# A change to a kernel

A Trainium2 kernel in raw Bass. Each change is traced through the code before it is run; then its result is given, and at the end why.

## The inputs

The reference program's inputs, by name, type and shape:

~~~text
x: float32 [8, 256, 256]
ctx_1024: float32 [8, 77, 256]
mask_Bx1xSxS2_ff1: float32 [8, 1, 256, 77]
g_xattn: float32 [1]
g_ffn: float32 [1]
L0_xattn_wq_w: float32 [256, 256]
L0_xattn_wq_b: float32 [256]
L0_xattn_wk_w: float32 [256, 256]
L0_xattn_wk_b: float32 [256]
L0_xattn_wv_w: float32 [256, 256]
L0_xattn_wv_b: float32 [256]
L0_xattn_wo_w: float32 [256, 256]
L0_xattn_wo_b: float32 [256]
L0_ffn_router_w: float32 [256, 4]
L0_ffn_router_b: float32 [4]
L0_ffn_w1: float32 [4, 256, 1024]
L0_ffn_w3: float32 [4, 256, 1024]
L0_ffn_w2: float32 [4, 1024, 256]
~~~

## The kernel

This version passes the check below. Parts that the changes do not touch are left out, as marked.

~~~python
from contextlib import ExitStack
import numpy as np
import concourse.bass as bass
from concourse import mybir
from concourse.alu_op_type import AluOpType as ALU
ACT = mybir.ActivationFunctionType
F32 = mybir.dt.float32
F32R = mybir.dt.float32r
BF16 = mybir.dt.bfloat16
I32 = mybir.dt.int32
U32 = mybir.dt.uint32
AX = mybir.AxisListType
P = 128
B, SQ, D = 8, 256, 256
SK = 77
H, DH = 16, 16
E, F, TOP = 4, 1024, 2
T = B * SQ
NT = T // P
QT = SQ // P
DC = D // P
HG = H // DC
HR = HG // 2
RT = HR * DH
GK = HG * SK
BK = 4 * SK
NC = -(-GK // P)
# ... lines 28 to 39 stand in the diff
TH = TILE // P
HALF = TILE // 2
FULLS = T * TOP // TILE
HALVES = E - 1
SLOTS = FULLS + HALVES
CAP = T + TILE
GROUPED_ROWS = E * CAP + (E - 1) * TILE
ROW = D + 8
STEPS = T // TILE
# ... lines 49 to 52 left out
RW = 64
FULL = [GB * SQ * TOP * (g + 1) // TILE - E + 1 for g in range(NG - 1)]
TAKEN = [0] + FULL + [FULLS, SLOTS]
EARLY = len(FULL)
# ... lines 57 to 60 left out
TURNS = [(i, c) for i in range(GN) for c in range(DC)]
PIECES = [TURNS[j:j + 3] for j in range(0, len(TURNS), 3)]
# ... lines 63 to 76 stand in the diff
    slot = np.arange(SLOTS)
    two = np.arange(2 * E)
# ... lines 79 to 92 stand in the diff
        def sem(name):
            return keep.enter_context(nc.semaphore(name))
        xall = sb("xall", [P, NT, D])
# ... lines 96 to 107 stand in the diff
        slot_no, slot_row = (line[:, 2 * E * E + STEPS + i * SLOTS:2 * E * E + STEPS + (i + 1) * SLOTS] for i in range(2))
        tail = line[:, 2 * E * E + STEPS + 2 * SLOTS:]
# ... lines 110 to 116 left out
        shared = sb("shared", [P, B * H * VH])
        ctxT = sb("ctxT", [P, DC, B * SK])
        tokens = sb("tokens", [P, NT, 4], I32)
        earlier = sb("earlier", [P, P], BF16)
# ... lines 121 to 141 left out
        one_row = sb("one_row", [P, P])
# ... lines 143 to 160 left out
        owner_no = sb("owner_no", [P, SLOTS])
        start_no = sb("start_no", [P, SLOTS])
        rows_out = shared[:, 0:2 * GN * ROW].rearrange("p (a t n) -> p a t n", a=2, t=GN)
        xn2T = ctxT[:].rearrange("p c n -> p (c n)")[:, 0:DC * GN * P].rearrange("p (j n) -> p j n", n=P)
# ... lines 165 to 177 stand in the diff
        rstd1 = sb("rstd1", [P, NT])
        mean_off = sb("mean_off", [P, NT])
        lowest = sb("lowest", [P, NS, HG])
        rden = sb("rden", [P, HG])
        ctxn = sb("ctxn", [P, 2, QT, H, DH])
        ctxnT = sb("ctxnT", [P, DC, SQ])
        meta = sb("meta", [P, 2, TH, ROW - D])
        att = ExitStack()
        kT = sb("kT", [P, DC, B * SK], stack=att)
# ... lines 187 to 203 stand in the diff
        xt_hi = sb("xt_hi", [P, 2, DC, TILE], F32R)
        xt_lo = sb("xt_lo", [P, 2, DC, TILE], F32R)
        act_g = sb("act_g", [P, 2, TILE])
        w2_hi = sb("w2_hi", [P, 2, 2, D], F32R)
# ... lines 208 to 210 left out
        y_out = sb("y_out", [P, 2, TH, D])
        inner = sb("inner", [P, NB, P])
# ... lines 213 to 242 stand in the diff
        exp_done, turned, turned_copied = sem("exp_done"), sem("turned"), sem("turned_copied")
        av_done, rden_done, ctx_done = sem("av_done"), sem("rden_done"), sem("ctx_done")
        wo_done, x2_done = sem("wo_done"), sem("x2_done")
        stat2_step, aggr2_step, stat2_done = sem("stat2_step"), sem("aggr2_step"), sem("stat2_done")
        rstd2_step, off2_done, norm2_done = sem("rstd2_step"), sem("off2_done"), sem("norm2_done")
        x2T_done, x2T_copied = sem("x2T_done"), sem("x2T_copied")
        lg_done, lg_copied = sem("lg_done"), sem("lg_copied")
        route_set, rt_step = sem("route_set"), sem("rt_step")
# ... lines 251 to 255 left out
        def wide(ap, n):
            return ap.unsqueeze(1).to_broadcast([ap.shape[0], n, ap.shape[1]])
# ... lines 258 to 269 left out
        def variance2(dve, k):
# ... lines 271 to 273 left out
            for i in range(GN):
                st = dve.bn_aggr(mv2[:, i], stats2[:, i])
            st.then_inc(aggr2_step, 1)
            dve.wait_ge(aggr2_step, k + 1)
            dve.tensor_scalar(vareps2[:], mv2[:, :, 1], EPS, None, ALU.add).then_inc(stat2_done, 1)
        def deviation2(pool, k):
# ... lines 280 to 282 left out
            pool.tensor_tensor(mean_off2[:], mv2[:, :, 0], rstd2[:], ALU.mult).then_inc(rstd2_step, 1)
            pool.wait_ge(rstd2_step, 2 * k + 2)
            pool.tensor_scalar(mean_off2[:], mean_off2[:], -1.0, 0.0, ALU.mult, ALU.add).then_inc(off2_done, 1)
        def norm2(act, k, some):
            act.wait_ge(off2_done, k + 1)
            if k > 1:
                act.wait_ge(scattered[k % 2], 16 * TOP * GN * (k // 2))
            for i in some:
                act.activation(rows_out[:, k % 2, i, 0:D], token_tile(GN * k + i), ACT.Identity,
                               bias=mean_off2[:, i:i + 1], scale=rstd2[:, i:i + 1]).then_inc(norm2_done, 1)
        def turn2(pe, k, j, bank=ps_route):
# ... lines 294 to 298 left out
            for o, (i, c) in enumerate(PIECES[j]):
                mm = pe.transpose(bank[:, o * P:(o + 1) * P], rows_out[:, k % 2, i, c * P:(c + 1) * P], ident)
# ... lines 301 to 307 left out
        def route_product(pe, k, bank=ps_route, tiles=range(GN)):
            pe.wait_ge(x2T_copied, len(PIECES) * (k + 1))
            for i in tiles:
                for c in range(DC):
                    mm = pe.matmul(bank[:, i * RW:(i + 1) * RW], xn2T[:, DC * i + c], rws[:, c, :],
# ... lines 313 to 365 left out
        def gates(pool, k):
            r = ROUTE * k
            pool.wait_ge(inverted, k + 1)
            pool.tensor_scalar(share[:, :, 0], total[:], tanh_g[:, 1:2], 0.0, ALU.mult, ALU.add).then_inc(rt_step, 1)
            pool.wait_ge(rt_step, r + 14)
            pool.tensor_tensor(share[:, :, 1], share[:, :, 0], behind[:], ALU.mult).then_inc(rt_step, 1)
            pool.wait_ge(rt_step, r + 15)
            pool.tensor_tensor(each[:], pick[:], share[:].unsqueeze(3).to_broadcast([P, GN, TOP, E]), ALU.mult).then_inc(rt_step, 1)
        def fill(pool, k):
            pool.wait_ge(rt_step, ROUTE * k + 16)
            if k > 1:
                pool.wait_ge(scattered[k % 2], 16 * TOP * GN * (k // 2))
            pool.tensor_tensor(rows_out[:, k % 2, :, D:D + E], each[:, :, 0], each[:, :, 1], ALU.add).then_inc(rt_step, 1)
            pool.tensor_copy(rows_out[:, k % 2, :, D + E:].bitcast(I32), tokens[:, GN * k:GN * (k + 1)]).then_inc(rt_step, 1)
        def rank(pe, k):
            pe.wait_ge(rt_step, ROUTE * k + 7)
            pe.wait_ge(lg_copied, k + 1)
# ... lines 383 to 389 stand in the diff
                      start=True, stop=False, skip_group_check=True)
            pe.matmul(ps_route[:, 0:GN * E], earlier[:], picks, start=False, stop=False, skip_group_check=True)
            for j in range(1, GN):
                pe.matmul(ps_route[:, j * E:GN * E], ones[:], picks[:, 0:(GN - j) * E], start=False, stop=False, skip_group_check=True)
            for j in range(GN):
                mm = pe.matmul(ps_route[:, GN * E:(GN + 1) * E], ones[:], picks[:, j * E:(j + 1) * E],
                               start=False, stop=(j == GN - 1), skip_group_check=True)
            mm.then_inc(rank_done, 1)
# ... lines 398 to 597 left out
        def unit_weights(e, f):
            return w13[:, bass.ds(e, 1), :, f * P:(f + 1) * P].rearrange("p o c n -> p (o c) n")
        def pair_w2(e, q):
# ... lines 601 to 606 stand in the diff
                def matrix(w):
                    return w.rearrange("(c p) n -> p c n", p=P)
                def load_x(i):
                    b0, b1 = X_PARTS[i]
                    sp.dma_start(xall[:, b0 * QT:b1 * QT, :], x[b0:b1].rearrange("b (t p) d -> p (b t) d", p=P)).then_inc(ld_x[i], 16)
                sp.dma_start(wks[:], matrix(wk)).then_inc(ld_wk, 16)
                for h in range(2):
                    mine = slice(h * BK, (h + 1) * BK)
                    sp.dma_start(ctxT[:, :, mine], matrix(ctx_t)[:, :, mine]).then_inc(ld_ctx[h], 16)
                load_x(0)
                sp.dma_start(wvs[:], matrix(wv)).then_inc(ld_wv, 16)
                load_x(1)
                sp.dma_start(wqs[:], matrix(wq)).then_inc(ld_wq, 16)
# ... lines 620 to 628 stand in the diff
                    sp.dma_start(w2s[:, e], matrix(w2[e])).then_inc(ld_w2, 16)
                sp.dma_start(grouped.rearrange("(k r) n -> k r n", r=TILE), pad_in.unsqueeze(0).to_broadcast([GROUPED_ROWS // TILE, TILE, ROW])).then_inc(padded, 16)
                sp.dma_start(out[T:T + TILE, :], pad_in[:, 0:D]).then_inc(out_begun, 16)
# ... lines 632 to 638 stand in the diff
                        sp.dma_start(xg[:, s], grouped[bass.ds(r, TILE), 0:D].rearrange("(t p) n -> p t n", p=P)).then_inc(x_in[s], 16)
                    sp.wait_ge(x2_done, b + 1)
                    sp.dma_start(out[b * SQ:(b + 1) * SQ, :].rearrange("(t p) d -> p t d", p=P), xall[:, b * QT:(b + 1) * QT, :]).then_inc(out_begun, 16)
                def load_x(s):
                    sp.wait_ge(x_turned, s - 1)
                    if s in TAKEN:
                        i = TAKEN.index(s)
                        sp.wait_ge(handed, HANDED[i])
# ... lines 647 to 663 left out
            def _(act):
                act.dma_start(small[:], small_in).then_inc(ld_small, 16)
                with nc.allow_non_contiguous_dma(reason="biases laid along the partitions"):
# ... lines 667 to 673 stand in the diff
                    if after_first(b):
                        act.wait_ge(xT_done, b)
                    for t in range(QT):
                        act.activation(xn[:, t], xall[:, bass.ds(b * QT + t, 1), :].rearrange("p o d -> p (o d)"), ACT.Identity,
                                       bias=mean_off[:, bass.ds(b * QT + t, 1)], scale=rstd1[:, bass.ds(b * QT + t, 1)]).then_inc(norm_done, 1)
                norm(0)
                act.wait_ge(ld_columns, 16)
# ... lines 681 to 708 left out
                def body(b, first=False, last=False):
# ... lines 710 to 736 left out
                    else:
                        exponent(b, 2, first)
                        if not first:
# ... lines 740 to 745 stand in the diff
                        probT_copy(b, 2, first)
                    exponent(b + 1, 0, False)
                def ending(b):
# ... lines 749 to 755 left out
                    turned2_copy(act, k, 0, ps_scores[0][:, 0])
# ... lines 757 to 766 stand in the diff
                act.wait_ge(mean_off_done, len(X_PARTS))
                for b in range(2, B - 1):
                    body(b)
                body(B - 1, last=True)
                ending(B - 1)
                def weights_hi(v, e, f):
                    if not (isinstance(v, int) and v < NB):
                        act.wait_ge(up_done, v - NB + 1)
                    act.copy(w_hi[:, f % NB], unit_weights(e, f)).then_inc(w_hi_done, 1)
# ... lines 776 to 794 left out
                def scale(s, a, e):
# ... lines 796 to 809 left out
                def slot(s, a):
                    first, last, n = is_slot(s, 0), is_slot(s, SLOTS - 1), tiles_of(s) * P
# ... lines 812 to 885 left out
                act.activation(column_in[:, 0], half[:, 0:DC], ACT.Silu)
                run_slots(slot, short)
            @block.gpsimd
# ... lines 889 to 900 stand in the diff
                    pool.tensor_tensor(rstd1[:, t0:t1], vareps1[:, t0:t1], half[:, t0:t1], ALU.pow).then_inc(rstd_done, 1)
                def keys(b, g):
                    if after_first(b):
                        pool.wait_ge(scores_done, 2 * (NS * (b - 1) + QT * (g + 1)))
                    pool.tensor_tensor(kblock[:, g], wide(kT[:, g, bass.ds(b * SK, SK)], HR),
                                       head_rows.unsqueeze(2).to_broadcast([P, HR, SK]), ALU.mult).then_inc(kblock_done, 1)
                def bias_add(b):
                    pool.wait_ge(norm_done, 2 * b + 2)
                    pool.tensor_tensor(xall[:, bass.ds(b * QT, QT), :], xall[:, bass.ds(b * QT, QT), :], wide(bos, QT),
                                       ALU.add).then_inc(biased, 1)
# ... lines 911 to 914 left out
                def body(b, first=False, last=False):
# ... lines 916 to 933 left out
                    if b == 1:
# ... lines 935 to 947 stand in the diff
                        else:
                            bias_add(b + 1)
                            scatter(pool, FINAL[b], COPIES[0:2])
# ... lines 951 to 973 stand in the diff
                body(B - 1, last=True)
# ... lines 975 to 1019 left out
            def _(dve):
                def sums(i, t0, t1):
                    dve.wait_ge(ld_x[i], 16)
                    for t in range(t0, t1):
                        dve.bn_stats(stats1[:, t], xall[:, t]).then_inc(stat_step, 1)
                def variance_of_x(i):
                    t0, t1 = (QT * b for b in X_PARTS[i])
# ... lines 1027 to 1031 left out
                def off_mean(i):
                    t0, t1 = (QT * b for b in X_PARTS[i])
# ... lines 1034 to 1042 left out
                def mask_scores(b, s, first):
                    n = NS * b + s
                    dve.wait_ge(scores_done, 2 * (n + 1))
                    if not first:
                        dve.wait_ge(exp_done, n + 1 - NS)
                    mask_tile = maskt[:, bass.ds(b * QT + s % QT, 1), :].unsqueeze(2).to_broadcast([P, 2, HG // 2, SK])
                    dve.tensor_tensor(score[:, s].rearrange("p (a h) k -> p a h k", a=2),
                                      ps_scores[s % 2][:, :, 0:BK].rearrange("p a (h k) -> p a h k", k=SK),
                                      mask_tile, ALU.mult).then_inc(masked, 1)
                def sink_zeros(b, s):
                    dve.wait_ge(masked, NS * b + s + 1)
                    dve.scalar_tensor_tensor(out=score[:, s], in0=score[:, s], scalar=0.0, in1=score[:, s],
                                             op0=ALU.is_equal, op1=ALU.add).then_inc(soft_step, 1)
                def find_lowest(b, s):
                    dve.wait_ge(soft_step, NS * b + s + 1)
                    dve.tensor_reduce(lowest[:, s], score[:, s], AX.X, ALU.min).then_inc(lowest_found, 1)
                def divide(b, s, first):
# ... lines 1060 to 1063 left out
                    dve.reciprocal(rden[:], ps_av[:, s // QT, :, DH]).then_inc(rden_done, 1)
                def context(b, s):
# ... lines 1066 to 1070 left out
                    dve.tensor_tensor(ctxn[:, b % 2, t, g * HG:(g + 1) * HG, :], ps_av[:, g, :, 0:DH],
                                      rden[:].unsqueeze(2).to_broadcast([P, HG, DH]), ALU.mult).then_inc(ctx_done, 1)
# ... lines 1073 to 1085 stand in the diff
                        if isinstance(b, int) and b == 1:
                            if s < 2:
                                sums(2, NT - 4 + 2 * s, NT - 2 + 2 * s)
                            elif s == 2:
# ... lines 1090 to 1126 left out
                            lag(dve, FOLLOW[b])
                for i in range(2):
# ... lines 1129 to 1167 stand in the diff
                body(1)
                dve.memset(taken, 0.0).then_inc(route_set, 1)
# ... lines 1170 to 1196 left out
                def slot(s, a):
                    last, n = is_slot(s, SLOTS - 1), tiles_of(s) * P
# ... lines 1199 to 1296 left out
            def _(pe):
                def turn_x(b):
# ... lines 1299 to 1304 stand in the diff
                        for t in range(QT):
                            mm = pe.transpose(ps_misc[:, c * SQ + t * P:c * SQ + (t + 1) * P], xn[:, t, c * P:(c + 1) * P], ident)
                    mm.then_inc(xT_done, 1)
                def project_q(b):
                    pe.wait_ge(xT_copied, b + 1)
                    for g in range(DC):
                        for c in range(DC):
# ... lines 1312 to 1325 stand in the diff
                        pe.wait_ge(q_copied, 2 * b + 2)
                    if t == 0:
                        pe.wait_ge(kblock_done, 2 * b + g + 1)
                    if not (first and s < 2):
                        pe.wait_ge(masked, NS * b + s - 1)
                    for i in range(2):
                        mine = slice(i * RT, (i + 1) * RT)
                        pe.matmul(ps_scores[s % 2][:, i, 0:BK], qT[mine, g, t * P:(t + 1) * P],
                                  kblock[mine, g].rearrange("p h k -> p (h k)"), start=True, stop=True).then_inc(scores_done, 1)
                def turn_p(b, s, first):
# ... lines 1336 to 1339 left out
                    for c in range(NC - 1):
                        mm = pe.transpose(ps_probT[:, c * P:(c + 1) * P], prob[:, s % 2, c * P:(c + 1) * P], ident)
                    mm.then_inc(turned, 1)
                def turn_p_end(b, s, first):
# ... lines 1344 to 1346 left out
                    pe.transpose(ps_probT4[0:ROWS[4], :], prob[:, s % 2, 4 * P:4 * P + ROWS[4]], ident).then_inc(turned, 1)
                def attend(b, s, first):
                    n = NS * b + s
# ... lines 1350 to 1359 stand in the diff
                    pe.wait_ge(ctx_done, NS * (b + 1))
                    if last:
                        pe.wait_ge(x2_done, b)
                    else:
                        pe.wait_ge(q_copied, 2 * (b + 3))
                    for g in range(DC):
                        for t in range(QT):
                            mm = pe.transpose(ps_misc[:, g * SQ + t * P:g * SQ + (t + 1) * P],
                                              ctxn[:, b % 2, t, g * HG:(g + 1) * HG, :].rearrange("p h n -> p (h n)"), ident)
                    mm.then_inc(ctxT_done, 1)
                def project_o(b):
                    pe.wait_ge(ctxT_copied, b + 1)
                    for t in range(QT):
                        for g in range(DC):
# ... lines 1374 to 1379 stand in the diff
                        if b - 1 not in BEGIN:
# ... lines 1381 to 1386 left out
                    if not first and not last:
                        turn_x(b + 1)
                    if not first:
                        attend(b - 1, 3, False)
# ... lines 1391 to 1397 stand in the diff
                    if b not in FOLLOW:
# ... lines 1399 to 1410 left out
                    if b in BEGIN and not last:
                        turn2(pe, BEGIN[b], 0)
                        pe.wait_ge(x2T_copied, len(PIECES) * BEGIN[b] + 1)
                    turn_p_end(b, 1, first)
# ... lines 1415 to 1420 stand in the diff
                        project_o(b - 1)
                    if b in BEGIN and not last:
# ... lines 1423 to 1431 left out
                    if last:
                        pe.wait_ge(masked, NS * B)
                        turn2(pe, BEGIN[b], 0, ps_scores[0][:, 0])
                    attend(b, 2, first)
                    if b in BEGIN and not last:
# ... lines 1437 to 1443 stand in the diff
                        if g == 0:
                            pe.wait_ge(ld_ctx[h], 16)
                        for c in range(DC):
                            mm = pe.matmul(ps_scores[g][:, h, 0:4 * SK], wks[:, c, g * P:(g + 1) * P], ctxT[:, c, h * 4 * SK:(h + 1) * 4 * SK],
                                           start=(c == 0), stop=(c == DC - 1))
# ... lines 1449 to 1487 stand in the diff
                    body(b)
                body(B - 1, last=True)
# ... lines 1490 to 1494 left out
                def turn_in(s, a):
# ... lines 1496 to 1498 left out
                    for c in range(DC):
                        for t in range(tiles_of(s)):
                            mm = pe.transpose(ps_x[:, c, t * P:(t + 1) * P], xg[:, a, t, c * P:(c + 1) * P], ident)
                    mm.then_inc(x_turned, 1)
                def up(u, f, a, n):
# ... lines 1504 to 1507 left out
                    for m in range(2):
                        for c in range(DC):
                            wh, wl = (w[:, f % NB, m * DC + c] for w in (w_hi, w_lo))
                            for lhs, rhs in ((wh, xt_hi), (wh, xt_lo), (wl, xt_hi)):
                                mm = pe.matmul(ps_gu[f % NB][:, m, 0:n], lhs, rhs[:, a, c, 0:n], start=(k == 0), stop=(k % (3 * DC) == 3 * DC - 1),
# ... lines 1513 to 1515 left out
                def down(s, f, a):
# ... lines 1517 to 1523 left out
                    for t in range(tiles_of(s)):
                        hh, hl = (h[:, f % NB, t * P:(t + 1) * P] for h in (hid_hi, hid_lo))
                        wh, wl = (w[:, f // 2 % 2, f % 2] for w in (w2_hi, w2_lo))
                        for i, (lhs, w) in enumerate(((hh, wh), (hh, wl), (hl, wh))):
                            mm = pe.matmul(ps_y[a][:, t], lhs, w, start=(f == 0 and t == 0 and i == 0),
# ... lines 1529 to 1605 left out
def kernel(**inputs):
# ... lines 1607 to 1609 left out
    arrays, args = {}, []
# ... lines 1611 to 1618 stand in the diff
        args.append(nc.dram_tensor(f"in_{name}", a.shape, mybir.dt.from_np(a.dtype), kind="ExternalInput").ap())
    result = nc.dram_tensor("out_x", (T + TILE, D), F32, kind="ExternalOutput").ap()
    grouped = nc.dram_tensor("grouped", (GROUPED_ROWS, ROW), F32, kind="Internal").ap()
    flamingo_block(nc, *args, result, grouped)
    r = run_bass_kernel_spmd(nc, [arrays], core_ids=[0])
    return r.results[0]["out_x"][0:T].reshape(B, SQ, D)
~~~

## The check

Each version is built for the chip and then run in the instruction-level simulator with its race detector on. The run must end, and the outputs must be finite and agree with the reference within bounds. A version can fail by a data race, a semaphore race, a deadlock, NaN or inf, wrong values, a read of memory that it has not written, or a refusal by the build. The simulator fills memory that was never written with NaN and refuses most reads of bytes that still belong to an earlier tile.

## Change 1, to the kernel above

~~~diff
--- before.py
+++ after.py
@@ -28,12 +28,14 @@
 ROWS = [min(P, GK - c * P) for c in range(NC)]
 HEAD0 = [c * P // SK for c in range(NC)]
 VH = DH + 1
-WIDTH = [((c * P + ROWS[c] - 1) // SK - HEAD0[c] + 1) * VH for c in range(NC)]
-VC = max(WIDTH)
+HEADS = [(c * P + ROWS[c] - 1) // SK - HEAD0[c] + 1 for c in range(NC)]
+HS = max(HEADS)
+STRIPS = [(c, h, max(c * P, h * SK), min(c * P + ROWS[c], (h + 1) * SK)) for c in range(NC) for h in range(HEAD0[c], HEAD0[c] + HEADS[c])]
+BY_ACT = 4
 NS = 2 * QT
 FC = F // P
 X_PARTS = ((0, 1), (1, B // 2), (B // 2, B))
-WARM = 14
+WARM = 12
 UNIT = 2.0 ** -30
 EPS = 1e-5
 TILE = 256
@@ -63,14 +65,8 @@
 NB = 4
 AHEAD = 3
 def constants():
-    row = np.arange(NC * P)
     ident = np.eye(P, dtype=np.float32)
     head_rows = (np.arange(P)[:, None] // DH % HR == np.arange(HR)[None]).astype(np.float32)
-    owner = np.zeros((P, NC, VC), np.float32)
-    for c in range(NC):
-        rows, cols = c * P + np.arange(ROWS[c])[:, None], HEAD0[c] * VH + np.arange(WIDTH[c])[None]
-        owner[:ROWS[c], c, :WIDTH[c]] = rows // SK == cols // VH
-    spread = (row[None] % SK == np.arange(SK)[:, None]).astype(np.float32)
     tie = (np.arange(E)[None, :] < np.arange(E)[:, None]).astype(np.float32).ravel()
     until = (np.arange(E)[None, :] <= np.arange(E)[:, None]).astype(np.float32).ravel()
     earlier = (np.arange(P)[:, None] < np.arange(P)[None, :]).astype(np.float32)
@@ -79,14 +75,13 @@
     until_two = (two[None, :] <= two[:, None]).astype(np.float32).ravel()
     to_next = np.where(two[1:] == E, 1 - E, 1)
     line = np.concatenate([tie, until, TILE * np.arange(STEPS), slot, TILE * slot, np.tile(CAP * np.arange(E), 2), until_two, to_next]).astype(np.float32)
-    small = np.concatenate([ident, earlier, np.repeat(line[None], P, 0)], 1)
-    select = np.concatenate([head_rows, owner.reshape(P, NC * VC), np.pad(spread, ((0, P - SK), (0, 0)))], 1)
+    small = np.concatenate([ident, earlier, head_rows, np.repeat(line[None], P, 0)], 1)
     tokens = np.zeros((P, NT, 4), np.int32)
     tokens[:, :, 0] = np.arange(NT)[None, :] * P + np.arange(P)[:, None]
     pad = np.zeros((TILE, ROW), np.int32)
     pad[:, D + E] = T + np.arange(TILE)
-    return {"small": small, "select": select, "tokens": tokens, "pad": pad.view(np.float32)}
-def flamingo_block(nc, x, ctx_t, mask, rows, columns, wq, wk, wv, wo, rw, w1, w3, w2, small_in, select_in, tokens_in, pad_in, out, grouped):
+    return {"small": small, "tokens": tokens, "pad": pad.view(np.float32)}
+def flamingo_block(nc, x, ctx_t, mask, rows, columns, wq, wk, wv, wo, rw, w1, w3, w2, small_in, tokens_in, pad_in, out, grouped):
     with ExitStack() as keep:
         def sb(name, shape, dt=F32, stack=keep):
             return stack.enter_context(nc.sbuf_tensor(name, shape, dt))
@@ -96,12 +91,12 @@
         w13 = sb("w13", [P, E, 2 * DC, F])
         w2s = sb("w2s", [P, E, FC, D])
         tanh_g = sb("tanh_g", [P, 2])
-        row_in = sb("row_in", [P, 2 * D + E + 2])
-        bvs, bos = row_in[:, 0:D], row_in[:, D:2 * D]
-        rbias, gate_in = row_in[:, 2 * D:2 * D + E], row_in[:, 2 * D + E:]
+        row_in = sb("row_in", [P, D + E + 2])
+        bos = row_in[:, 0:D]
+        rbias, gate_in = row_in[:, D:D + E], row_in[:, D + E:]
         rws = sb("rws", [P, DC, RW])
-        small = sb("small", [P, 2 * P + 6 * E * E + STEPS + 2 * SLOTS + 4 * E - 1])
-        ident, earlier_in, line = small[:, 0:P], small[:, P:2 * P], small[:, 2 * P:]
+        small = sb("small", [P, 2 * P + HR + 6 * E * E + STEPS + 2 * SLOTS + 4 * E - 1])
+        ident, earlier_in, head_rows, line = small[:, 0:P], small[:, P:2 * P], small[:, 2 * P:2 * P + HR], small[:, 2 * P + HR:]
         tie = line[:, 0:E * E].rearrange("p (i j) -> p i j", i=E)
         until = line[:, E * E:2 * E * E].rearrange("p (i j) -> p i j", i=E)
         tile_steps = line[:, 2 * E * E:2 * E * E + STEPS]
@@ -165,13 +160,12 @@
         xg = sb("xg", [P, 2, TH, D])
         ps_route = keep.enter_context(nc.psum_tensor("ps_route", [P, 512], F32))
         ps_probT4 = ps_route[:, 384:512]
-        vals_rows = shared[:].rearrange("p (b n) -> p b n", b=B)
-        vals = shared[0:SK].rearrange("p (b n) -> p b n", b=B)
+        vals = shared[0:SK].rearrange("p (h b g n) -> p h b g n", h=HG, b=B, g=DC)
         wks, wvs = xg[:, 0], xg[:, 1]
         wos = sb("wos", [P, DC, D])
-        column_in = sb("column_in", [P, 2, DC])
-        bqs, bks = column_in[:, 0], column_in[:, 1]
-        blank = one_row
+        column_in = sb("column_in", [P, 3, DC])
+        bqs, bks, bvs = column_in[:, 0], column_in[:, 1], column_in[:, 2]
+        blank = sb("blank", [P, 512], F32R)
         stats1 = sb("stats1", [P, NT, 6])
         mv1 = sb("mv1", [P, NT, 2])
         vareps1 = sb("vareps1", [P, NT])
@@ -187,17 +181,13 @@
         wqs = sb("wqs", [P, DC, D], stack=att)
         xn = sb("xn", [P, QT, D], stack=att)
         xnT = sb("xnT", [P, DC, SQ], stack=att)
-        select = sb("select", [P, HR + NC * VC + NC * P], stack=att)
-        head_rows = select[:, 0:HR]
-        owner = select[:, HR:HR + NC * VC].rearrange("p (c n) -> p c n", c=NC)
-        spread = select[:, HR + NC * VC:]
         qT = sb("qT", [P, DC, SQ], stack=att)
         kblock = sb("kblock", [P, DC, HR, SK], stack=att)
         maskt = sb("maskt", [P, NT, SK], stack=att)
         score = sb("score", [P, NS, HG, SK], stack=att)
         prob = sb("prob", [P, 2, HG * SK], stack=att)
         probT = sb("probT", [P, 2, NC, P], stack=att)
-        vblock = sb("vblock", [P, NC, B, DC, VC], stack=att)
+        vblock = sb("vblock", [P, NC, HS, B, DC, VH], stack=att)
         att.close()
         w_hi = sb("w_hi", [P, NB, 2 * DC, P], F32R)
         w_lo = sb("w_lo", [P, NB, 2 * DC, P], F32R)
@@ -213,30 +203,30 @@
         ps_scores = [keep.enter_context(nc.psum_tensor(f"ps_scores{i}", [P, 2, 512], F32)) for i in range(2)]
         ps_probT, ps_wide, ps_misc = (keep.enter_context(nc.psum_tensor(n, [P, 512], F32)) for n in ("ps_probT", "ps_wide", "ps_misc"))
         ps_av = ps_wide[:, 0:DC * HG * VH].rearrange("p (g h n) -> p g h n", g=DC, h=HG)
-        ps_vals = [(ps_probT, ps_route), (ps_scores[1][:, 0], ps_scores[1][:, 1])]
+        ps_vals = [ps_probT, ps_route, ps_wide, ps_misc]
         def halves(bank):
             return bank.rearrange("p (m n) -> p m n", m=2)
         ps_gu = [halves(bank) for bank in (ps_scores[0][:, 0], ps_scores[0][:, 1], ps_scores[1][:, 0], ps_probT[:])]
         ps_x = halves(ps_scores[1][:, 1])
         ps_y = [halves(bank) for bank in (ps_wide[:], ps_misc[:])]
         ld_x = [sem(f"ld_x{i}") for i in range(len(X_PARTS))]
-        ld_small, ld_select, ld_rows, ld_columns, ld_mask = sem("ld_small"), sem("ld_select"), sem("ld_rows"), sem("ld_columns"), sem("ld_mask")
+        ld_small, ld_rows, ld_columns, ld_mask = sem("ld_small"), sem("ld_rows"), sem("ld_columns"), sem("ld_mask")
         ld_ctx = [sem(f"ld_ctx{i}") for i in range(2)]
         ld_wk, ld_wv, ld_wq, ld_wo, ld_rw = sem("ld_wk"), sem("ld_wv"), sem("ld_wq"), sem("ld_wo"), sem("ld_rw")
         ld_tokens, ld_w13, ld_w2 = sem("ld_tokens"), sem("ld_w13"), sem("ld_w2")
         padded, out_begun = sem("padded"), sem("out_begun")
-        cleared = sem("cleared")
+        cleared, rws_cleared, ones_set, vblock_cleared = sem("cleared"), sem("rws_cleared"), sem("ones_set"), sem("vblock_cleared")
         mean_off_done = sem("mean_off_done")
         mask_ready = sem("mask_ready")
         keys_done, keys_copied = sem("keys_done"), sem("keys_copied")
         vals_done, vals_copied = sem("vals_done"), sem("vals_copied")
-        bo_ready = sem("bo_ready")
+        bo_done, bo_ready = sem("bo_done"), sem("bo_ready")
         tanh_done = sem("tanh_done")
         stat_step, aggr_step, stat_done, rstd_done, norm_done = sem("stat_step"), sem("aggr_step"), sem("stat_done"), sem("rstd_done"), sem("norm_done")
         xT_done, xT_copied = sem("xT_done"), sem("xT_copied")
         q_done, q_copied = sem("q_done"), sem("q_copied")
         kblock_done = sem("kblock_done")
-        vspread_done, vblock_done = sem("vspread_done"), sem("vblock_done")
+        ld_vblock = [sem(f"ld_vblock{i}") for i in range(2)]
         ctxT_done, ctxT_copied = sem("ctxT_done"), sem("ctxT_copied")
         biased = sem("biased")
         scores_done, masked, soft_step, lowest_found, lowered = sem("scores_done"), sem("masked"), sem("soft_step"), sem("lowest_found"), sem("lowered")
@@ -383,7 +373,7 @@
             if k:
                 pe.wait_ge(ranked, k)
             else:
-                pe.wait_ge(route_set, 4)
+                pe.wait_ge(route_set, 3)
                 pe.wait_ge(based, 1)
             picks = chosen_b[:].rearrange("p t e -> p (t e)")
             pe.matmul(ps_route[:, 0:(GN + 1) * E].rearrange("p (t e) -> p t e", e=E), one_row[0:1, :], wide(base[0:1, :], GN + 1),
@@ -601,6 +591,13 @@
             return w2s[:, bass.ds(e, 1), 2 * q:2 * q + 2, :].rearrange("p o f n -> p (o f) n")
         def is_slot(s, n):
             return isinstance(s, int) and s == n
+        def place_values(eng, i, some):
+            eng.wait_ge(vblock_cleared, 1)
+            eng.wait_ge(ones_set, 1)
+            eng.wait_ge(vals_copied, B // 2 * (i + 1))
+            mine = slice(i * B // 2, (i + 1) * B // 2)
+            for c, h, r0, r1 in some:
+                eng.dma_start(vblock[r0 - c * P:r1 - c * P, c, h - HEAD0[c], mine], vals[r0 - h * SK:r1 - h * SK, h, mine]).then_inc(ld_vblock[i], 16)
         with nc.Block() as block:
             @block.sync
             def _(sp):
@@ -620,9 +617,11 @@
                 sp.dma_start(maskt[:], mask.rearrange("b o (t p) k -> p (b o t) k", p=P)).then_inc(ld_mask, 16)
                 load_x(2)
                 sp.dma_start(wos[:], matrix(wo)).then_inc(ld_wo, 16)
-                sp.wait_ge(cleared, 5)
+                sp.wait_ge(rws_cleared, 1)
                 sp.dma_start(rws[:, :, 0:E], matrix(rw)).then_inc(ld_rw, 16)
                 sp.dma_start(tokens[:], tokens_in).then_inc(ld_tokens, 16)
+                place_values(sp, 0, STRIPS[:-BY_ACT])
+                place_values(sp, 1, STRIPS)
                 for e in range(E):
                     for m, w in enumerate((w1, w3)):
                         sp.dma_start(w13[:, e, m * DC:(m + 1) * DC, :], matrix(w[e])).then_inc(ld_w13, 16)
@@ -632,7 +631,7 @@
                 for b in range(B):
                     if b >= B - 2:
                         s = b - (B - 2)
-                        sp.wait_ge(vals_done, 2)
+                        sp.wait_ge(vals_done, 4)
                         sp.wait_ge(handed, HAND * (s + 1))
                         sp.wait_ge(scattered[s], 16 * TOP * GN)
                         r = sp.value_load(slot_start[0:1, s:s + 1], min_val=0, max_val=GROUPED_ROWS - TILE)
@@ -667,7 +666,6 @@
                     act.dma_start(column_in[:].rearrange("p m c -> p (m c)"), columns.rearrange("(m p) -> p m", p=P)).then_inc(ld_columns, 16)
                 act.wait_ge(ld_ctx[1], 16)
                 act.dma_start(row_in[:], rows.unsqueeze(0).to_broadcast([P, rows.shape[0]])).then_inc(ld_rows, 16)
-                act.dma_start(select[:], select_in).then_inc(ld_select, 16)
                 def norm(b):
                     if isinstance(b, int) and b < 2:
                         act.wait_ge(mean_off_done, b + 1)
@@ -740,6 +738,10 @@
                             ctxT_copy(b - 1)
                         probT_copy(b, 1, first)
                         exponent(b, 3, first)
+                        if first:
+                            act.wait_ge(bo_done, 1)
+                            act.wait_ge(tanh_done, 1)
+                            act.activation(bos, ps_misc[:, 0:D], ACT.Copy, scale=tanh_g[:, 0:1]).then_inc(bo_ready, 1)
                         if b in FOLLOW:
                             ranks_copy(act, FOLLOW[b])
                             odds_by_table(act, FOLLOW[b])
@@ -757,10 +759,25 @@
                     norm2(act, k, range(2, GN))
                     probT_copy(b, 3, False)
                     turned2_copy(act, k, 1, ps_scores[0][:, 1])
+                def vals_copy(b):
+                    act.wait_ge(vals_done, b // 2 + 1)
+                    if b == 0:
+                        act.wait_ge(ones_set, 1)
+                    for g in range(DC):
+                        st = act.copy(vals[:, :, b, g, 0:DH],
+                                      ps_vals[b // 2][0:SK, b % 2 * D + g * P:b % 2 * D + (g + 1) * P].rearrange("p (h n) -> p h n", n=DH))
+                    st.then_inc(vals_copied, 1)
                 xT_copy(0)
                 act.wait_ge(ld_rows, 16)
                 act.activation(tanh_g[:], gate_in, ACT.Tanh).then_inc(tanh_done, 1)
+                vals_copy(0)
+                vals_copy(1)
                 q_copy(0)
+                vals_copy(2)
+                vals_copy(3)
+                place_values(act, 0, STRIPS[-BY_ACT:])
+                for b in range(B // 2, B):
+                    vals_copy(b)
                 exponent(0, 0, True)
                 body(0, first=True)
                 body(1)
@@ -889,12 +906,11 @@
             def _(pool):
                 pool.memset(half[:], -0.5).then_inc(cleared, 1)
                 pool.memset(euler[:], float(np.e))
-                pool.memset(blank[:], 0.0).then_inc(cleared, 1)
-                pool.wait_ge(cleared, 2)
-                pool.memset(shared[P // 2:], 0.0).then_inc(cleared, 1)
-                pool.wait_ge(cleared, 3)
-                pool.memset(vals.rearrange("p b (h n) -> p b h n", n=VH)[:, :, :, DH:], 1.0).then_inc(cleared, 1)
-                pool.memset(rws[:], 0.0).then_inc(cleared, 1)
+                pool.memset(blank[:].bitcast(F32), 0.0).then_inc(cleared, 1)
+                pool.memset(vals[:, :, :, :, DH:], 1.0).then_inc(ones_set, 1)
+                pool.memset(rws[:], 0.0).then_inc(rws_cleared, 1)
+                pool.memset(vblock[:], 0.0).then_inc(vblock_cleared, 1)
+                pool.memset(one_row[:], 1.0).then_inc(cleared, 1)
                 def rsqrt(i):
                     t0, t1 = (QT * b for b in X_PARTS[i])
                     pool.wait_ge(stat_done, i + 1)
@@ -935,13 +951,17 @@
                         rsqrt(2)
                     if b in FINAL and not last:
                         keys(b + 1, 0)
-                    elif not last:
+                    elif not last and not first:
                         bias_add(b + 1)
                     if b - 1 in FINAL:
                         scatter(pool, FINAL[b - 1], COPIES[6:8])
                     lower(b, 3)
                     if not last:
                         keys(b + 1, 1)
+                    if first:
+                        pool.wait_ge(bo_ready, 1)
+                        bias_add(b)
+                        bias_add(b + 1)
                     if b in FINAL:
                         if last:
                             scatter(pool, FINAL[b], COPIES[1:8])
@@ -951,23 +971,17 @@
                 pool.wait_ge(cleared, 1)
                 rsqrt(0)
                 rsqrt(1)
-                pool.wait_ge(ld_select, 16)
+                pool.wait_ge(ld_small, 16)
                 pool.wait_ge(keys_copied, 1)
                 keys(0, 0)
                 pool.wait_ge(ld_mask, 16)
                 pool.tensor_scalar(maskt[:], maskt[:], -UNIT / np.sqrt(DH), 0.0, ALU.mult, ALU.add).then_inc(mask_ready, 1)
                 pool.wait_ge(keys_copied, 2)
                 keys(0, 1)
-                pool.wait_ge(tanh_done, 1)
-                pool.wait_ge(ld_rows, 16)
-                pool.tensor_scalar(bos, bos, tanh_g[:, 0:1], 0.0, ALU.mult, ALU.add).then_inc(bo_ready, 1)
-                pool.wait_ge(bo_ready, 1)
-                bias_add(0)
                 body(0, first=True)
                 body(1)
                 pool.wait_ge(ld_tokens, 16)
                 pool.memset(ones[:], 1.0).then_inc(route_set, 1)
-                pool.memset(one_row[:], 1.0).then_inc(route_set, 1)
                 pool.tensor_copy(earlier[:], earlier_in).then_inc(route_set, 1)
                 for b in range(2, B - 1):
                     body(b)
@@ -1073,13 +1087,6 @@
                 def finish(b, s, first):
                     divide(b, s, first)
                     context(b, s)
-                def values(c, i):
-                    dve.wait_ge(vspread_done, 2 * c + i + 1)
-                    n = WIDTH[c]
-                    half_b = slice(i * B // 2, (i + 1) * B // 2)
-                    dve.tensor_tensor(vblock[0:ROWS[c], c, half_b, :, 0:n].rearrange("p b g n -> p (b g) n"),
-                                      ps_vals[0][i][0:ROWS[c], 0:B * n].rearrange("p (a n) -> p a n", n=n),
-                                      wide(owner[0:ROWS[c], c, 0:n], B), ALU.mult).then_inc(vblock_done, 1)
                 def body(b):
                     for s in range(NS):
                         mask_scores(b, s, False)
@@ -1129,39 +1136,12 @@
                     sums(i, *(QT * b for b in X_PARTS[i]))
                     variance_of_x(i)
                     off_mean(i)
-                dve.wait_ge(cleared, 4)
-                dve.wait_ge(ld_rows, 16)
-                for i in range(2):
-                    if i:
-                        dve.wait_ge(mask_ready, 1)
-                        mask_scores(0, 0, True)
-                        sink_zeros(0, 0)
-                        find_lowest(0, 0)
-                    dve.wait_ge(vals_done, i + 1)
-                    for j in range(4):
-                        dve.tensor_tensor(vals[:, 4 * i + j, :].rearrange("p (h n) -> p h n", n=VH)[:, :, 0:DH],
-                                          ps_vals[i][j // 2][0:SK, (j % 2) * D:(j % 2 + 1) * D].rearrange("p (h n) -> p h n", n=DH),
-                                          bvs[0:SK, :].rearrange("p (h n) -> p h n", n=DH), ALU.add).then_inc(vals_copied, 1)
-                dve.wait_ge(ld_select, 16)
-                values(0, 0)
-                values(0, 1)
-                mask_scores(0, 1, True)
-                values(1, 0)
-                sink_zeros(0, 1)
-                values(1, 1)
-                find_lowest(0, 1)
-                values(2, 0)
-                values(2, 1)
-                mask_scores(0, 2, True)
-                values(3, 0)
-                values(3, 1)
-                values(NC - 1, 0)
-                values(NC - 1, 1)
-                for s in range(2, NS):
-                    if s > 2:
-                        mask_scores(0, s, True)
-                    t0 = NT - 8 + 2 * (s - 2)
-                    sums(2, t0, t0 + 2)
+                dve.wait_ge(mask_ready, 1)
+                for s in range(NS):
+                    mask_scores(0, s, True)
+                    if s > 1:
+                        t0 = NT - 8 + 2 * (s - 2)
+                        sums(2, t0, t0 + 2)
                     sink_zeros(0, s)
                     find_lowest(0, s)
                 finish(0, 0, True)
@@ -1299,6 +1279,10 @@
                     pe.wait_ge(norm_done, 2 * b + 2)
                     if after_first(b):
                         pe.wait_ge(q_copied, 2 * b)
+                    if b == 1:
+                        pe.wait_ge(vals_copied, B)
+                    if b == 2:
+                        pe.wait_ge(bo_ready, 1)
                     if not (isinstance(b, int) and b <= 2):
                         pe.wait_ge(x2_done, b - 2)
                     for c in range(DC):
@@ -1312,14 +1296,6 @@
                             mm = pe.matmul(ps_misc[:, g * SQ:(g + 1) * SQ], wqs[:, c, g * P:(g + 1) * P], xnT[:, c, :],
                                            start=(c == 0), stop=(c == DC - 1))
                     mm.then_inc(q_done, 1)
-                def spread_v(c, i):
-                    if c:
-                        pe.wait_ge(vblock_done, 2 * (c - 1) + i + 1)
-                    n = WIDTH[c]
-                    pe.matmul(ps_vals[0][i][0:ROWS[c], 0:B * n].rearrange("p (b g n) -> p b g n", g=DC, n=n),
-                              spread[:, c * P:c * P + ROWS[c]],
-                              vals_rows[:, i * B // 2:(i + 1) * B // 2, :].rearrange("p b (g n) -> p b g n", g=DC)[:, :, :, HEAD0[c] * VH:HEAD0[c] * VH + n],
-                              start=True, stop=True).then_inc(vspread_done, 1)
                 def scores(b, s, first):
                     g, t = s // QT, s % QT
                     if s == 0:
@@ -1350,10 +1326,11 @@
                     pe.wait_ge(turned_copied, 2 * (n + 1))
                     if not (first and s == 0):
                         pe.wait_ge(ctx_done, n)
+                    if s == 0 and b % (B // 2) == 0:
+                        pe.wait_ge(ld_vblock[b // (B // 2)], 16 * len(STRIPS))
                     for c in range(NC):
-                        w = WIDTH[c]
-                        mm = pe.matmul(ps_av[:].rearrange("p g h n -> p g (h n)")[:, :, HEAD0[c] * VH:HEAD0[c] * VH + w], probT[0:ROWS[c], s % 2, c, :],
-                                       vblock[0:ROWS[c], c, bass.ds(b, 1), :, 0:w].rearrange("p o g n -> p (o g) n"),
+                        mm = pe.matmul(ps_av[:, :, HEAD0[c]:HEAD0[c] + HEADS[c], :], probT[0:ROWS[c], s % 2, c, :],
+                                       vblock[0:ROWS[c], c, 0:HEADS[c], b].rearrange("p s g n -> p g s n"),
                                        start=(c == 0), stop=(c == NC - 1), skip_group_check=True)
                     mm.then_inc(av_done, 1)
                 def turn_ctx(b, last):
@@ -1374,6 +1351,13 @@
                             mm = pe.matmul(ps_misc[:, t * D:(t + 1) * D], ctxnT[:, g, t * P:(t + 1) * P], wos[:, g, :],
                                            start=(g == 0), stop=(g == DC - 1))
                     mm.then_inc(wo_done, 1)
+                def project_bias():
+                    pe.wait_ge(q_copied, 4)
+                    pe.wait_ge(ld_columns, 16)
+                    pe.wait_ge(ld_rows, 16)
+                    for g in range(DC):
+                        pe.matmul(ps_misc[:, 0:D], bvs[:, g:g + 1].to_broadcast([P, P]), wos[:, g, :], start=(g == 0), stop=False)
+                    pe.matmul(ps_misc[:, 0:D], one_row[0:1, :], bos[0:1, :], start=False, stop=True).then_inc(bo_done, 1)
                 def body(b, first=False, last=False):
                     if not first:
                         turn_p(b - 1, 3, False)
@@ -1391,7 +1375,7 @@
                     if b in FOLLOW:
                         route_product(pe, FOLLOW[b])
                     if first:
-                        pe.wait_ge(vblock_done, 2 * NC)
+                        pe.wait_ge(vals_copied, B)
                         pe.wait_ge(ld_wo, 16)
                         pe.wait_ge(ld_rw, 16)
                     turn_p(b, 0, first)
@@ -1415,6 +1399,8 @@
                     if not last:
                         scores(b + 1, 0, False)
                     attend(b, 1, first)
+                    if first:
+                        project_bias()
                     if b in FOLLOW:
                         rank(pe, FOLLOW[b])
                     if not first:
@@ -1437,7 +1423,7 @@
                         turn2(pe, BEGIN[b], 2)
                 pe.wait_ge(cleared, 2)
                 for i in range(WARM):
-                    pe.matmul(ps_misc[:, 0:P], blank[:], blank[:], start=True, stop=True)
+                    pe.matmul(ps_misc[:], blank[:, 0:P], blank[:], start=True, stop=True)
                 pe.wait_ge(ld_wk, 16)
                 for g in range(DC):
                     for h in range(2):
@@ -1449,39 +1435,27 @@
                     mm.then_inc(keys_done, 1)
                 pe.wait_ge(ld_small, 16)
                 turn_x(0)
-                def values(i, some):
-                    for j in some:
+                def values(i):
+                    for j in range(2):
                         for c in range(DC):
-                            mm = pe.matmul(ps_vals[i][j // 2][0:SK, (j % 2) * D:(j % 2 + 1) * D],
-                                           ctxT[:, c, (4 * i + j) * SK:(4 * i + j + 1) * SK],
+                            mm = pe.matmul(ps_vals[i][0:SK, j * D:(j + 1) * D], ctxT[:, c, (2 * i + j) * SK:(2 * i + j + 1) * SK],
                                            wvs[:, c, :], start=(c == 0), stop=(c == DC - 1))
-                    if some[-1] == 3:
-                        mm.then_inc(vals_done, 1)
+                    mm.then_inc(vals_done, 1)
                 pe.wait_ge(ld_wv, 16)
-                values(0, range(0, 2))
+                values(0)
                 pe.wait_ge(ld_wq, 16)
                 project_q(0)
-                values(0, range(2, 4))
+                values(1)
                 scores(0, 0, True)
                 pe.wait_ge(keys_copied, 2)
-                values(1, range(0, 4))
-                pe.wait_ge(vals_copied, B)
-                pe.wait_ge(ld_select, 16)
-                spread_v(0, 0)
-                spread_v(0, 1)
                 scores(0, 1, True)
-                spread_v(1, 0)
-                spread_v(1, 1)
+                values(2)
+                pe.wait_ge(q_copied, 2)
+                values(3)
                 scores(0, 2, True)
-                spread_v(2, 0)
                 turn_x(1)
-                spread_v(2, 1)
                 scores(0, 3, True)
-                spread_v(3, 0)
-                spread_v(3, 1)
                 project_q(1)
-                spread_v(4, 0)
-                spread_v(4, 1)
                 body(0, first=True)
                 body(1)
                 for b in range(2, B - 1):
@@ -1611,8 +1585,8 @@
     laid = {"x": inputs["x"],
             "ctx_t": np.asarray(inputs["ctx_1024"]).transpose(2, 0, 1).reshape(D, B * SK),
             "mask": inputs["mask_Bx1xSxS2_ff1"],
-            "rows": np.concatenate([inputs[n] for n in ("L0_xattn_wv_b", "L0_xattn_wo_b", "L0_ffn_router_b", "g_xattn", "g_ffn")]),
-            "columns": np.concatenate([inputs[n] for n in ("L0_xattn_wq_b", "L0_xattn_wk_b")])}
+            "rows": np.concatenate([inputs[n] for n in ("L0_xattn_wo_b", "L0_ffn_router_b", "g_xattn", "g_ffn")]),
+            "columns": np.concatenate([inputs[n] for n in ("L0_xattn_wq_b", "L0_xattn_wk_b", "L0_xattn_wv_b")])}
     for name, a in list(laid.items()) + [(n, inputs[n]) for n in _WEIGHTS] + list(constants().items()):
         a = np.ascontiguousarray(a)
         arrays[f"in_{name}"] = a
~~~

### Trace

1. Hunks in order.
 - Constants: `HEADS`, `HS`, `STRIPS`, `BY_ACT`; `WARM` 12; `owner`, `spread`, `select` go; `head_rows` moves into `small`.
 - Buffers: `row_in` loses bv, `column_in` gains it; `vals` becomes `(h b g n)` over `shared`; `blank` is its own F32R buffer; `vblock` is `[P, NC, HS, B, DC, VH]`.
 - PSUM: `ps_vals` = `ps_probT`, `ps_route`, `ps_wide`, `ps_misc`.
 - Semaphores: `rws_cleared`, `ones_set`, `vblock_cleared`, `bo_done`, `ld_vblock[0..1]` added; `ld_select`, `vspread_done`, `vblock_done` removed.
 - `rank` waits `route_set` 3.
 - `place_values` DMAs on SP and ACT; `xg` load waits `vals_done` 4.
 - ACT: `vals_copy`, scaled `bos`. Pool: memsets, `bias_add` moved. DVE: `values` gone. PE: `attend`, `project_bias`, `values`, startup order.
 - Host: rows and columns arrays.

2. Shapes. GK = 616, NC = 5, ROWS = 128,128,128,128,104; HEAD0 = 0,1,3,4,6; HEADS = 2,3,2,3,2; HS = 3. That gives 12 strips: 8 on SP for half 0, 4 on ACT, and 12 on SP for half 1. `vblock` is 5·3·8·2·17 = 4080 floats, as before (5·8·2·51). `vals` is 8·8·2·17 = 2176 columns, all of `shared`. `small` adds HR = 4 columns on both sides. Columns: 768 values fill `[P, 3, DC]`. Semaphores grow by three net.

3. Does the strip arithmetic give the right values? Strip (c=1, h=1) has r0 = 128, r1 = 154: it goes to partitions 0..25 of chunk 1, slot 0, from `vals` rows 51..76. Both sides are [26, 4, 2, 17]. `vals_copy` puts column g·128 + h·16 + n at `vals[:, h, b, g, n]`, which is head g·8 + h. `attend` reads `[R, g, s, n]` against `ps_av[:, :, HEAD0:HEAD0+HEADS, :]`, so the shapes match. Unplaced rows are zeroed by `pool.memset(vblock[:], 0.0)`, and every strip waits `vblock_cleared`. Correct.

4. Does dropping bv from the values keep the result? The ones column gives the denominator over the same probabilities, so normalised ctx + bv carries bv through wo. `project_bias` forms bv@wo in two K = 128 products and adds bo through `one_row[0:1, :]`; ACT then scales by `tanh_g[:, 0:1]`, as the old Pool line did. Algebra closes.

5. Is `one_row` written before PE reads it in `project_bias`? Its memset increments `cleared` to 3, and no printed line waits for 3. PE has by then passed `kblock_done`, raised by a later Pool instruction. The Trainium skill's GPSIMD page says each core takes its instructions in turn and completion needs all eight, so a later Pool completion covers the memset. The same chain covers `rank`, with `route_set` now counting 3.

6. PSUM banks at startup. `values(0)` goes to `ps_probT`, `values(1)` to `ps_route`, `values(2)` to `ps_wide`; `values(3)` goes to `ps_misc` after `pe.wait_ge(q_copied, 2)`. `vals_copy(b)` waits `vals_done` b//2 + 1, matching the bank. `turn_x(1)` and the first body both wait `vals_copied` B. `project_bias` takes `ps_misc` after `q_copied` 4. The next user, `turn_x(2)`, waits `bo_ready`; `turn_ctx(0)` needs `q_copied` 6, which lies behind `turn_x(2)`. No bank is shared unguarded.

7. Deadlock? ACT's printed order is `vals_copy(0)`, `vals_copy(1)`, `q_copy(0)`, `vals_copy(2)`, `vals_copy(3)`, DMAs, `vals_copy(4..7)`, exponents. PE supplies values(0), q, values(1), scores 0 and 1, values(2), then `q_copied` 2, values(3): each is met. Pool waits for `bo_ready` only after `lower(0, 3)` and `keys(1, 1)`, which lets ACT finish `exponent(0, 3)`. `biased` still counts batch 0, then 1. No cycle in the printed lines.

8. `ld_vblock[0]` totals (8 + 4)·16 = 192 and `ld_vblock[1]` 12·16 = 192. `attend` waits for `16 * len(STRIPS)` = 192, the full sum, so no partial mix can meet it. The wait is taken only at s = 0 with b = 0 and b = 4.

9. Who next writes the bytes the strips read? `vals` is `shared[0:SK]`, and `rows_out = shared[:, 0:2 * GN * ROW]` lies over it. ROW = 264, and 2·GN·264 must fit 2176, so GN is at most 4 and a group at most two batches. Group 0 fills `rows_out[:, 0]`; tile 0 takes columns 0..255 on all partitions. Half 1 of `vals` at h = 0 covers columns 4·34 = 136 to 271. The bytes overlap.

10. Is that write ordered after the half-1 DMAs? `norm2(act, 0, ...)` waits `off2_done`; its `scattered` wait applies only for k > 1. The DMA's own completion count is `ld_vblock[1]`. That name is new, so no unchanged hidden line can mention it, and its sole wait is PE's, in `attend(4, 0)`. The DMA page says completion is not FIFO per issuing engine, and no printed line before group 0's `norm2` waits for a later SP transfer.

11. Can group 0 start only after `attend(4, 0)`? `BEGIN` itself is left out. Printed clues: `BEGIN[b]` exists at B − 1; `turn2` piece 0 (tiles 0 and 1) comes before `project_o(b - 1)` in a body; `route_set` is prepared just after `body(1)`; `ending` finishes tiles 2 onward of its group. With two-batch groups, k = 0 falls in body 2 or 3. Batch 4's first attend is in body 4. So ACT's `norm2` writes precede the only wait.

12. Did the old code have this hole? There the readers of `vals` were PE matmuls, whose `vspread_done` led through DVE to `vblock_done`, awaited before body 0. Removing that chain and replacing it with a half-1 wait delayed to batch 4 opens it. Half 0 is safe: `attend(0, 0)` waits before any `rows_out` write can follow.

13. Other places. `xg` over `wvs` is guarded by `vals_done` 4. The shift of the `att` buffers under `w_lo` depends on left-out waits and is not judged. The step-0 stationary `bvs` reads one column per partition within its row; the Trainium skill states no bar.

14. Weighing: the arithmetic, banks and waits hold, but the SP strip reads of `shared` for batches 4 to 7 have no order with `norm2`'s write of `rows_out` for group 0. By timing the DMAs would usually be long done, so values would look right; a detector that demands an order should report the pair. Forecast: a data race on `shared`.

Verdict before the run: it fails with a data race (chance of passing: 17 in 100).

### Result

The version failed with a data race.

~~~text
RaceCondition: Single-core race (core 0)
WRITE(shared) without proper synchronization with prior op READ(shared) that updates ld_vblock1 to 16, but this WRITE only waited on ld_vblock1 >= 0. The prior op is SDMA packets on HWDGE queue of SP (qSPDynamicHW) engines 0,1,2,3,4,5,6,7,8,9,10 (#20 on engine 0).
Prior Instruction I-79 :  SP DMACopy wait:S[vals_copied]>=8 out=[dt.float32@vblock_set+136:[[4080, 77], [1, 136]]] in=[dt.float32@shared_set+136:[[2176, 77], [1, 136]]] queue=qSPDynamicHW mode=Copy oob_is_err=True cce_op=AluOpType.bypass single_packet=False ant_dge_precooked=False  update:S[ld_vblock1]+=16
Current Instruction I-934 : ACT Activation wait:S[off2_done]>=1 out=[dt.float32@shared_set:[[2176, 128], [1, 256]]] in=[dt.float32@xall_set:[[4096, 128], [1, 256]], dt.float32@mean_off2_set:[[4, 128], [1, 1]], dt.float32@rstd2_set:[[4, 128], [1, 1]], 0] func=ActivationFunctionType.Identity  update:S[norm2_done]++1
~~~

## Trying a fix

Steps 9 to 11 found it: I-79 is an SP strip read of `shared`, I-934 ACT's `norm2` write with `ld_vblock1` at 0. The group-0 writer needs the full 192; waiting in `norm2`, ahead of `fill`'s chain, spares `attend(0, 0)` from waiting for half 1.

~~~diff
--- before.py
+++ after.py
@@ -276,4 +276,6 @@
         def norm2(act, k, some):
             act.wait_ge(off2_done, k + 1)
+            if k == 0:
+                act.wait_ge(ld_vblock[1], 16 * len(STRIPS))
             if k > 1:
                 act.wait_ge(scattered[k % 2], 16 * TOP * GN * (k // 2))
~~~

All 12 half-1 strips must land before ACT first writes `rows_out`; later groups follow in ACT's order, and `fill` likely follows through routing. SP issues those strips after `vals_copied` reaches 8, which needs nothing from `norm2`, so no cycle appears. The wait takes the full 192, and no buffer grows. The remaining risk is a hidden second fault, chiefly the shifted `att` buffers under `w_lo`, whose waits are left out. Chance of passing: 77 in 100.

The patched version passed the check.

The pass confirms that one wait in `norm2` orders the strips before group 0's writes; the patched version was not run on a chip. It cures the fault by requiring the completion that the writer lacked. It holds ACT at group 0's `norm2`, with the ACT instructions behind it, until half 1 lands. That `fill` follows "through routing" leans on left-out lines, as the forecast's "likely" admits; the detector reported nothing there.

## Why change 1 failed

By the Trainium skill's DMA page, only a DMA's full completion increment shows that all its data has landed; ACT's `norm2` followed no wait for it. Before the change PE matmuls read `vals`, and `pe.wait_ge(vblock_done, 2 * NC)`, in body 0 ahead of `turn_p(b, 0, first)`, closed those reads. On a chip no wait orders the pair either; whether the write ever overtakes the reads was not tried.

The trace in hindsight. The forecast was right, and by the reported cause; steps 9 and 10 decided it. One detail is false: step 12 has `vblock_done` awaited before body 0, but the wait stands inside body 0, under `if first:`; the conclusion does not change.

Step 11 rested on `BEGIN`, which is left out, so "body 2 or 3" is a guess; the message settles that no wait on `ld_vblock1` precedes the write, not which body holds it. Step 14's remark that the DMAs "would usually be long done" is not run. No second fault showed. The patched version, with only the guard in `norm2` added, settles the doubts closed in steps 5 to 7, and the `att` shift left open in step 13, for the simulator only.

To carry over. When a DMA reads an overlaid buffer, check that the next engine write to those bytes follows, directly or through other semaphores, a wait for that DMA's full completion count, not only that the consumer of the copied data does.
